# A change to a kernel

A Trainium2 kernel in raw Bass for eight cores. Each change is traced through the code before it is run; then its result is given, and at the end why.

## The inputs

The reference program's inputs, by name, type and shape, before any split over the cores:

~~~text
x: float32 [16, 512, 256]
adj: float32 [16, 512, 512]
nodemask: float32 [16, 512]
L0_gnn_Wq_w: float32 [256, 256]
L0_gnn_Wq_b: float32 [256]
L0_gnn_Wk_w: float32 [256, 256]
L0_gnn_Wk_b: float32 [256]
L0_gnn_Wv_w: float32 [256, 256]
L0_gnn_Wv_b: float32 [256]
L1_gnn_Wqk: float32 [256, 512]
L1_gnn_Wv: float32 [256, 256]
~~~

## The kernel

This version passes the check below. Parts that the changes do not touch are left out, as marked.

~~~python
from contextlib import ExitStack
import numpy as np
import concourse.bass as bass
from concourse import mybir
F32 = mybir.dt.float32
F32R = mybir.dt.float32r
ALU = mybir.AluOpType
ACT = mybir.ActivationFunctionType
AX_X = mybir.AxisListType.X
CORES = 8
P = 128
LN_EPS = 1e-5
DMA = 16
class Graph:
    def __init__(self, number):
        self.number = number
    def count(self, per, k):
        return self.number * per + k
def graph_layers_kernel(nc, x, adj, adjT, nodemask, wq_cols, wk, wvT, bv, wqkT, wv1, out):
    B, N, D = x.shape
    T = N // P
    KD = D // P
    VC = D + 2
    C_BK = KD * (D + 1)
    C_MASK = C_BK + KD
    INV_SCALE = 1.0 / float(D) ** 0.5
    WARM_UPS = 19
# ... lines 28 to 32 left out
    first, second = Graph(0), Graph(1)
    with ExitStack() as ctx:
        def sb(name, shape, dt=F32):
            return ctx.enter_context(nc.sbuf_tensor(name, shape, dt))
        def sem(name):
            return ctx.enter_context(nc.semaphore(name))
        def f32(t):
            return t.bitcast(F32)
        ps = ctx.enter_context(nc.psum_tensor("ps", [P, 8, 512], F32))
        BANK_WARM, BANK_BIAS, BANK_BQBK, BANK_M0, BANK_M1 = 5, 4, 0, 6, 1
        BANK_TR = 0
        BANK_SPROJ = (2, 6)
        BANK_S2PROJ = (6, 2)
        BANK_V = (4, 5, 6, 7)
        BANK_S = (2, 3, 4, 5)
        BANK_PV = (0, 2, 3, 1)
        BANK_S2 = ((4, 5, 6, 7), (5, 6, 0, 2))
        BANK_V2 = ((4, 1, 3, 2), (5, 6, 4, 0))
        BANK_SMALL = 7
        m1_psum_rows = ps[:, BANK_M1, :].rearrange("p (k d) -> p k d", k=KD)
        def small(n, col, width):
            at = n.number * 256 + col
            return ps[:, BANK_SMALL, at:at + width]
        MAX_COL, SUM_COL = P, P + 8
        def score_bank(t):
            return ps[:, BANK_S[t]]
        def v2_tile(n, t):
            return ps[:, BANK_V2[n.number][t], 0:D]
        ident, ones, neg_half = sb("ident", [P, P]), sb("ones", [P, P]), sb("neg_half", [P, T])
        wk_sb, wq_sb = sb("wk_sb", [P, KD * D]), sb("wq_sb", [P, C_MASK + B * T])
        wk_rows = wk_sb[:].rearrange("p (k d) -> p k d", k=KD)
        wq_bq = wq_sb[:, 0:C_BK].rearrange("p (k d) -> p k d", k=KD)
        bk_col, mask_col = wq_sb[:, C_BK:C_MASK], wq_sb[:, C_MASK:C_MASK + B * T]
        mask_scaled = sb("mask_scaled", [P, B, T])
        bqbk_1, bqbk_col = sb("bqbk_1", [P, 1]), sb("bqbk_col", [P, 1])
        wvT_sb, wqkT_sb, wv1_sb = sb("wvT_sb", [P, KD, D]), sb("wqkT_sb", [P, 2 * KD, D]), sb("wv1_sb", [P, KD, D])
        bv_all = sb("bv_all", [P, D])
        M0h, M0l = sb("M0h", [P, KD, D], F32R), sb("M0l", [P, KD, D], F32R)
        wqkh, wqkl = sb("wqkh", [P, 2 * KD, D], F32R), sb("wqkl", [P, 2 * KD, D], F32R)
        M1h, M1l = sb("M1h", [P, KD, D], F32R), sb("M1l", [P, KD, D], F32R)
        Wvh, Wvl = sb("Wvh", [P, KD, VC], F32R), sb("Wvl", [P, KD, VC], F32R)
        W1h, W1l = sb("W1h", [P, KD, D], F32R), sb("W1l", [P, KD, D], F32R)
        sbias, bqbk = sb("sbias", [P, KD]), sb("bqbk", [P, 1])
        x_in = [sb(f"x_in{i}", [P, T, D]) for i in range(B)]
        adjT_in = [sb(f"adjT_in{i}", [P, T, N]) for i in range(B)]
        adj_in = [sb(f"adj_in{i}", [P, T, N]) for i in range(B)]
        mask_all = [sb(f"mask_all{i}", [P, N]) for i in range(B)]
        x1 = [sb(f"x1_{i}", [P, T, D]) for i in range(B)]
        hT = [(sb(f"hTh{i}", [P, KD, N], F32R), sb(f"hTl{i}", [P, KD, N], F32R)) for i in range(B)]
        h2T = [(sb("h2Th0", [P, KD, N], F32R), sb("h2Tl0", [P, KD, N], F32R)), hT[0]]
        soft = [sb(f"soft{i}", [P, T]) for i in range(B)]
        xn, xn2 = sb("xn", [P, T, D]), sb("xn2", [P, T, D])
# ... lines 85 to 87 left out
        e_row = sb("e_row", [P, T])
# ... lines 89 to 96 left out
        w_products = sb("w_products", [P, T, N])
        w_log = [sb(f"w_log{i}", [P, T]) for i in range(B)]
        max4, neg_max4, neg_max = sb("max4", [T, 1]), sb("neg_max4", [T, P]), sb("neg_max", [P, 1])
        w_exp, w_sum, w_inv = sb("w_exp", [P, T]), sb("w_sum", [P, 1]), sb("w_inv", [P, 1])
        sv = sb("sv", [P, T, D])
        x_landed = [[sem(f"x_landed0{part}") for part in "ab"], [sem("x_landed1")]]
        adjT_landed = [sem(f"adjT_landed{i}") for i in range(B)]
        adj_landed = [sem(f"adj_landed{i}") for i in range(B)]
        mask_landed = [sem(f"mask_landed{i}") for i in range(B)]
        w0_landed, wqk_landed = sem("w0_landed"), sem("wqk_landed")
        wv_landed, wv1_landed, bv_landed = sem("wv_landed"), sem("wv1_landed"), sem("bv_landed")
        ones_ready, const_ready, v_ones = sem("ones_ready"), sem("const_ready"), sem("v_ones")
        mask_ready, bqbk_ready = sem("mask_ready"), sem("bqbk_ready")
        m0_psum, m0h_ready, m0_ready = sem("m0_psum"), sem("m0h_ready"), sem("m0_ready")
        wvh_ready, wvcol_ready, wv_ready = sem("wvh_ready"), sem("wvcol_ready"), sem("wv_ready")
        bias_psum, bias_ready = sem("bias_psum"), sem("bias_ready")
        wqkh_ready, wqkl_ready = sem("wqkh_ready"), sem("wqkl_ready")
        m1_psum, m1h_ready, m1_ready = sem("m1_psum"), sem("m1h_ready"), sem("m1_ready")
        w1h_ready, w1_ready = sem("w1h_ready"), sem("w1_ready")
# ... lines 116 to 121 left out
        v_psum, vh_ready, vl_ready, e_ready = sem("v_psum"), sem("vh_ready"), sem("vl_ready"), sem("e_ready")
# ... lines 123 to 136 left out
        y_by_pool, y_by_dve, stored = sem("y_by_pool"), sem("y_by_dve"), sem("stored")
        X_PARTS, HALVES, TILES1 = (slice(0, 2), slice(2, 4)), (1, 0), (2, 3, 0, 1)
        DVE_XN1 = T - 1
        ACT_XN2 = T // 2
        block = ctx.enter_context(nc.Block())
        @block.sync
        def _(sp):
            sp.dma_start(x_in[0][:, X_PARTS[1]], x_rows[0][:, X_PARTS[1]]).then_inc(x_landed[0][1], DMA)
            sp.wait_ge(const_ready, 3)
            sp.dma_start(wq_sb[:], wq_cols).then_inc(w0_landed, DMA)
            sp.wait_ge(x_landed[0][1], DMA)
            sp.dma_start(wvT_sb[:], wvT.rearrange("(k p) d -> p k d", p=P)).then_inc(wv_landed, DMA)
            sp.dma_start(x_in[1][:], x_rows[1]).then_inc(x_landed[1][0], DMA)
            sp.dma_start(wqkT_sb[:], wqkT.rearrange("(k p) d -> p k d", p=P)).then_inc(wqk_landed, DMA)
            sp.dma_start(bv_all[:], bv.rearrange("(a d) -> a d", a=1).to_broadcast([P, D])).then_inc(bv_landed, DMA)
            sp.dma_start(adjT_in[0][:], adjT_rows[0]).then_inc(adjT_landed[0], DMA)
            for i in range(B):
                if i > 0:
                    sp.dma_start(wv1_sb[:], wv1.rearrange("(k p) d -> p k d", p=P)).then_inc(wv1_landed, DMA)
                    sp.dma_start(adjT_in[i][:], adjT_rows[i]).then_inc(adjT_landed[i], DMA)
                sp.dma_start(mask_all[i][:], nodemask[i:i + 1, :].to_broadcast([P, N])).then_inc(mask_landed[i], DMA)
                sp.dma_start(adj_in[i][:], adj_rows[i]).then_inc(adj_landed[i], DMA)
            stores = 0
            def store(n, tiles):
                sp.dma_start(out_rows[n.number, :, tiles], x1[n.number][:, tiles]).then_inc(stored, DMA)
                return stores + 1
            for tiles in slice(0, 2), slice(2, 3), slice(3, 4):
                sp.wait_ge(y_by_pool, tiles.stop)
                stores = store(first, tiles)
            for tiles in slice(0, 2), slice(2, 3), slice(3, 4):
                sp.wait_ge(y_by_dve, tiles.stop)
                stores = store(second, tiles)
            sp.wait_ge(stored, stores * DMA)
        @block.gpsimd
        def _(pool):
            def power(ve, rstd, var_sem, var_done, rstd_sem):
                pool.wait_ge(var_sem, var_done)
                nc.gpsimd.tensor_tensor(rstd[:], ve[:], neg_half[:], ALU.pow).then_inc(rstd_sem, 1)
            def power_half(half, tiles):
                pool.wait_ge(var1_half, half + 1)
                nc.gpsimd.tensor_tensor(rstd1[:, tiles], ve1[:, tiles], neg_half[:, tiles], ALU.pow).then_inc(rstd1_half, 1)
            def add_value_bias(n):
                nc.gpsimd.tensor_tensor(x_in[n.number][:], x_in[n.number][:],
                                        bv_all[:].rearrange("p (o d) -> p o d", o=1).to_broadcast([P, T, D]),
                                        ALU.add).then_inc(xbv_ready, 1)
            def mask_adjacency(n):
                pool.wait_ge(adj_landed[n.number], DMA)
                pool.wait_ge(mask_landed[n.number], DMA)
                for t in range(T):
                    adj_t = adj_in[n.number][:, t]
                    nc.gpsimd.tensor_tensor(adj_t, adj_t, mask_all[n.number][:], ALU.mult).then_inc(adjm_ready, 1)
            def add_residual(n, t):
                pool.wait_ge(sv_ready, t + 1)
                x1_t = x1[n.number][:, t]
                nc.gpsimd.tensor_tensor(x1_t, sv[:, t], x1_t, ALU.add).then_inc(y_by_pool, 1)
            nc.gpsimd.memset(ones[:], 1.0).then_inc(ones_ready, 1)
            nc.gpsimd.memset(ident[:], 0.0).then_inc(const_ready, 1)
            nc.gpsimd.memset(neg_half[:], -0.5).then_inc(const_ready, 1)
            pool.wait_ge(const_ready, 2)
            nc.gpsimd.affine_select(out=ident[:], in_=ident[:], compare_op=ALU.not_equal, fill=1.0, base=0,
                                    pattern=[[-1, P]], channel_multiplier=1).then_inc(const_ready, 1)
            for half, part in enumerate(HALVES):
                power_half(half, X_PARTS[part])
            power(ve1, rstd1, var1, 1, rstd1_ready)
            pool.wait_ge(bv_landed, DMA)
            pool.wait_ge(xn_by_dve, DVE_XN1)
            pool.wait_ge(xn_by_act, T - DVE_XN1)
            pool.wait_ge(wqkl_ready, 1)
            add_value_bias(first)
            pool.wait_ge(xn_by_act, T - DVE_XN1 + T)
            add_value_bias(second)
            power(ve2, rstd2, var2, 1, rstd2_ready)
            pool.wait_ge(xn2_by_dve, T - ACT_XN2)
            mask_adjacency(first)
            mask_adjacency(second)
            power(ve2, rstd2, var2, 2, rstd2_ready)
            for t in range(T):
                add_residual(first, t)
        @block.scalar
        def _(act):
            def normalise1(n, t):
                act.wait_ge(nmr1_ready, n.count(1, 1))
                nc.scalar.activation(xn[:, t], x_in[n.number][:, t], ACT.Identity, bias=nmr1[:, t:t + 1],
                                     scale=rstd1[:, t:t + 1]).then_inc(xn_by_act, 1)
            def normalise2(n):
                act.wait_ge(nmr2_ready, n.count(1, 1))
                for t in range(ACT_XN2):
                    nc.scalar.activation(xn2[:, t], x1[n.number][:, t], ACT.Identity, bias=nmr2[:, t:t + 1],
                                         scale=rstd2[:, t:t + 1]).then_inc(xn2_by_act, 1)
            def hT_high(n, k):
                act.wait_ge(hT_psum, n.count(KD, k + 1))
                nc.scalar.activation(hT[n.number][0][:, k], ps[:, BANK_TR + k], ACT.Relu).then_inc(hTh_ready, 1)
            def sT_high(n, k):
                act.wait_ge(sT_psum, n.count(KD, k + 1))
                nc.scalar.activation(sTh[:, k], ps[:, BANK_SPROJ[n.number] + k], ACT.Identity, bias=sbias[:, k:k + 1]
                                     ).then_inc(sTh_ready, 1)
            def v_high(n, pair):
                act.wait_ge(v_psum, n.count(T, 2 * pair + 2))
                tiles, banks = slice(2 * pair, 2 * pair + 2), slice(BANK_V[2 * pair], BANK_V[2 * pair] + 2)
                nc.scalar.activation(vh[:, tiles, 0:D], ps[:, banks, 0:D], ACT.Identity).then_inc(vh_ready, 1)
            def exp_scores(n, t):
                act.wait_ge(s_psum, n.count(T, t + 1))
                act.wait_ge(e_ready, n.count(2, t // 2 + 1))
                nc.scalar.activation(score_bank(t), score_bank(t), ACT.Exp, bias=e_row[:, t:t + 1]).then_inc(exp_ready, 1)
            def P_high(n, t):
                act.wait_ge(p_ready, n.count(T, t + 1))
                nc.scalar.activation(Ph[:, t], score_bank(t), ACT.Identity).then_inc(ph_ready, 1)
            def h2T_high(n, k):
                act.wait_ge(h2T_psum, n.count(KD, k + 1))
                nc.scalar.activation(h2T[n.number][0][:, k], ps[:, BANK_TR + k], ACT.Relu).then_inc(h2Th_ready, 1)
            def s2T_high(n, k):
                act.wait_ge(s2T_psum, n.count(KD, k + 1))
                nc.scalar.activation(s2Th[:, k], ps[:, BANK_S2PROJ[n.number] + k], ACT.Identity).then_inc(s2Th_ready, 1)
            def exp_w(n):
                act.wait_ge(negmax_ready, n.count(1, 1))
                nc.scalar.activation(w_exp[:], w_log[n.number][:], ACT.Exp, bias=neg_max[:], accum_out=w_sum[:]
                                     ).then_inc(wexp_ready, 1)
            def softmax(n):
                act.wait_ge(winv_ready, n.count(1, 1))
                nc.scalar.activation(soft[n.number][:], w_exp[:], ACT.Copy, scale=w_inv[:]).then_inc(soft_ready, 1)
            def softmax_v(n, t):
                act.wait_ge(soft_ready, n.count(1, 1))
                act.wait_ge(v2_psum[n.number], t + 1)
                nc.scalar.activation(sv[:, t], v2_tile(n, t), ACT.Copy, scale=soft[n.number][:, t:t + 1]
                                     ).then_inc(sv_ready, 1)
            nc.scalar.dma_start(x_in[0][:, X_PARTS[0]], x_rows[0][:, X_PARTS[0]]).then_inc(x_landed[0][0], DMA)
            act.wait_ge(const_ready, 3)
            nc.scalar.dma_start(wk_sb[:], wk).then_inc(w0_landed, DMA)
            normalise1(first, TILES1[3])
            act.wait_ge(m0_psum, 1)
            nc.scalar.activation(M0h[:], ps[:, BANK_M0:BANK_M0 + KD, 0:D], ACT.Identity).then_inc(m0h_ready, 1)
            hT_high(first, 0)
            hT_high(first, 1)
            act.wait_ge(wv_landed, DMA)
            nc.scalar.activation(Wvh[:, :, 0:D], wvT_sb[:], ACT.Identity).then_inc(wvh_ready, 1)
            act.wait_ge(bias_ready, 1)
            sT_high(first, 0)
            sT_high(first, 1)
            act.wait_ge(wqk_landed, DMA)
            nc.scalar.activation(wqkh[:], wqkT_sb[:], ACT.Identity).then_inc(wqkh_ready, 1)
            normalise1(second, 0)
            v_high(first, 0)
            normalise1(second, 1)
# ... lines 280 to 291 left out
            P_high(first, 3)
            act.wait_ge(m1_psum, 1)
            nc.scalar.activation(M1h[:], m1_psum_rows, ACT.Identity).then_inc(m1h_ready, 1)
            sT_high(second, 0)
            sT_high(second, 1)
# ... lines 297 to 326 left out
        def _(dve):
            def stats(n, t):
                nc.vector.bn_stats(st1[:, t], x_in[n.number][:, t]).then_inc(stats1, 1)
            def variance(st, mom, ve, stats_sem, stats_done, mom_sem, mom_done, var_sem):
                dve.wait_ge(stats_sem, stats_done)
                nc.vector.tensor_tensor(mom[:, 0], st[:, :, 1], st[:, :, 4], ALU.add).then_inc(mom_sem, 1)
                nc.vector.tensor_tensor(mom[:, 1], st[:, :, 1], st[:, :, 4], ALU.subtract).then_inc(mom_sem, 1)
                nc.vector.scalar_tensor_tensor(out=mom[:, 2], in0=st[:, :, 2], scalar=D * LN_EPS, in1=st[:, :, 5],
                                               op0=ALU.add, op1=ALU.add).then_inc(mom_sem, 1)
                dve.wait_ge(mom_sem, mom_done + 2)
                nc.vector.scalar_tensor_tensor(out=mom[:, 3], in0=mom[:, 1], scalar=0.25, in1=mom[:, 1],
                                               op0=ALU.mult, op1=ALU.mult).then_inc(mom_sem, 1)
                dve.wait_ge(mom_sem, mom_done + 4)
                nc.vector.scalar_tensor_tensor(out=ve, in0=mom[:, 2], scalar=1.0 / D, in1=mom[:, 3],
                                               op0=ALU.mult, op1=ALU.add).then_inc(var_sem, 1)
            def variance1_half(half, tiles):
                variance(st1[:, tiles], mom1[:, :, tiles], ve1[:, tiles], stats1, 2 * half + 2, moments1, 4 * half, var1_half)
            def variance1_second():
                variance(st1[:], mom1[:], ve1[:], stats1, 2 * T, moments1, 8, var1)
            def variance2(n):
                variance(st2[:], mom2[:], ve2[:], stats2, n.count(T, T), moments2, 4 * n.number, var2)
            def neg_mean_rstd(mom, rstd, nmr, rstd_sem, rstd_done, nmr_sem):
                dve.wait_ge(rstd_sem, rstd_done)
                nc.vector.scalar_tensor_tensor(out=nmr[:], in0=mom[:, 0], scalar=-0.5, in1=rstd[:],
                                               op0=ALU.mult, op1=ALU.mult).then_inc(nmr_sem, 1)
            def normalise2(n):
                dve.wait_ge(nmr2_ready, n.count(1, 1))
                for t in range(ACT_XN2, T):
                    nc.vector.tensor_scalar(xn2[:, t], x1[n.number][:, t], rstd2[:, t:t + 1], nmr2[:, t:t + 1],
                                            ALU.mult, ALU.add).then_inc(xn2_by_dve, 1)
            def relu_low(high, low, k, high_sem, low_sem, n):
                dve.wait_ge(high_sem, n.count(KD, k + 1))
                nc.vector.scalar_tensor_tensor(out=low[:, k], in0=ps[:, BANK_TR + k], scalar=0.0, in1=f32(high[:, k]),
                                               op0=ALU.max, op1=ALU.subtract).then_inc(low_sem, 1)
            def hT_low(n, k):
                relu_low(*hT[n.number], k, hTh_ready, hTl_ready, n)
            def h2T_low(n, k):
                relu_low(*h2T[n.number], k, h2Th_ready, h2Tl_ready, n)
            def sT_low(n, k):
                dve.wait_ge(sTh_ready, n.count(KD, k + 1))
                nc.vector.scalar_tensor_tensor(out=sTl[:, k], in0=ps[:, BANK_SPROJ[n.number] + k], scalar=sbias[:, k:k + 1],
                                               in1=f32(sTh[:, k]), op0=ALU.add, op1=ALU.subtract
                                               ).then_inc(sTl_ready, 1)
            def s2T_low(n, k):
                dve.wait_ge(s2Th_ready, n.count(KD, k + 1))
                nc.vector.tensor_tensor(s2Tl[:, k], ps[:, BANK_S2PROJ[n.number] + k], f32(s2Th[:, k]), ALU.subtract
                                        ).then_inc(s2Tl_ready, 1)
            def v_low(n, pair):
                tiles, banks = slice(2 * pair, 2 * pair + 2), slice(BANK_V[2 * pair], BANK_V[2 * pair] + 2)
                dve.wait_ge(vh_ready, n.count(2, pair + 1))
                nc.vector.tensor_tensor(vl[:, tiles], ps[:, banks, 0:D], f32(vh[:, tiles, 0:D]), ALU.subtract
                                        ).then_inc(vl_ready, 1)
                nc.vector.tensor_scalar(e_row[:, tiles], ps[:, banks, D], bqbk[:], None, ALU.add).then_inc(e_ready, 1)
            def weigh(n, t):
                dve.wait_ge(exp_ready, n.count(T, t + 1))
                if t == 0:
                    dve.wait_ge(adjT_landed[n.number], DMA)
                nc.vector.tensor_tensor(score_bank(t), score_bank(t), adjT_in[n.number][:, t], ALU.mult).then_inc(p_ready, 1)
            def P_low(n, t):
                dve.wait_ge(ph_ready, n.count(T, t + 1))
                nc.vector.tensor_tensor(Pl[:, t], score_bank(t), f32(Ph[:, t]), ALU.subtract).then_inc(pl_ready, 1)
            def residual(n, t):
                bank = BANK_PV[t]
                dve.wait_ge(pv_psum, n.count(T, t + 1))
                nc.vector.reciprocal(row_inv[:, t:t + 1], ps[:, bank, D:D + 1]).then_inc(inv_ready, 1)
                dve.wait_ge(inv_ready, n.count(T, t + 1))
                dve.wait_ge(xbv_ready, n.count(1, 1))
                nc.vector.scalar_tensor_tensor(out=x1[n.number][:, t], in0=ps[:, bank, 0:D],
                                               scalar=row_inv[:, t:t + 1], in1=x_in[n.number][:, t],
                                               op0=ALU.mult, op1=ALU.add).then_inc(x1_ready, 1)
                dve.wait_ge(x1_ready, n.count(T, t + 1))
                nc.vector.bn_stats(st2[:, t], x1[n.number][:, t]).then_inc(stats2, 1)
            def row_score(n, t):
                dve.wait_ge(s2_psum, n.count(T, t + 1))
                dve.wait_ge(adjm_ready, n.count(T, t + 1))
                dve.wait_ge(mask_ready, 1)
                nc.vector.tensor_tensor_reduce(out=w_products[:, t], in0=ps[:, BANK_S2[n.number][t]],
                                               in1=adj_in[n.number][:, t], scale=mask_scaled[:, n.number, t:t + 1], scalar=0.0,
                                               op0=ALU.mult, op1=ALU.add, accum_out=w_log[n.number][:, t:t + 1]
                                               ).then_inc(w_ready, 1)
            def tile_maxima(n):
                dve.wait_ge(wlogT_psum, n.count(1, 1))
                nc.vector.tensor_reduce(max4[:], small(n, 0, P)[0:T], AX_X, ALU.max).then_inc(max4_ready, 1)
                dve.wait_ge(max4_ready, n.count(1, 1))
                nc.vector.tensor_scalar(neg_max4[:], small(n, 0, P)[0:T], max4[:], -1.0, ALU.max, ALU.mult
                                        ).then_inc(negmax4_ready, 1)
            def maximum(n):
                dve.wait_ge(max_psum, n.count(1, 1))
                nc.vector.tensor_reduce(neg_max[:], small(n, MAX_COL, T), AX_X, ALU.min).then_inc(negmax_ready, 1)
            def inverse_sum(n):
                dve.wait_ge(sum_psum, n.count(1, 1))
                nc.vector.reciprocal(w_inv[:], small(n, SUM_COL, 1)).then_inc(winv_ready, 1)
# ... lines 419 to 422 left out
            def normalise_first(t):
                nc.vector.tensor_scalar(xn[:, t], x_in[0][:, t], mean1[:, t:t + 1], rstd1[:, t:t + 1],
                                        ALU.subtract, ALU.mult).then_inc(xn_by_dve, 1)
            for half, part in enumerate(HALVES):
                tiles = X_PARTS[part]
                dve.wait_ge(x_landed[0][part], DMA)
                for t in range(tiles.start, tiles.stop):
                    stats(first, t)
                variance1_half(half, tiles)
                nc.vector.tensor_scalar(mean1[:, tiles], mom1[:, 0, tiles], 0.5, None, ALU.mult).then_inc(mean1_ready, 1)
            dve.wait_ge(rstd1_half, 1)
            dve.wait_ge(mean1_ready, 2)
            normalise_first(TILES1[0])
            normalise_first(TILES1[1])
            dve.wait_ge(rstd1_half, 2)
            nc.vector.scalar_tensor_tensor(out=nmr1[:, TILES1[3]:TILES1[3] + 1], in0=mom1[:, 0, TILES1[3]:TILES1[3] + 1],
                                           scalar=-0.5, in1=rstd1[:, TILES1[3]:TILES1[3] + 1],
                                           op0=ALU.mult, op1=ALU.mult).then_inc(nmr1_ready, 1)
            normalise_first(TILES1[2])
            dve.wait_ge(m0h_ready, 1)
            nc.vector.tensor_tensor(M0l[:], ps[:, BANK_M0:BANK_M0 + KD, 0:D], f32(M0h[:]), ALU.subtract
                                    ).then_inc(m0_ready, 1)
            hT_low(first, 0)
            hT_low(first, 1)
            dve.wait_ge(w0_landed, 2 * DMA)
            nc.vector.tensor_tensor(bqbk_1[:], bk_col[:, 1:2], wq_bq[:, 1, D:D + 1], ALU.mult).then_inc(bqbk_ready, 1)
            dve.wait_ge(m0_psum, 1)
            nc.vector.tensor_copy(Wvh[:, :, D], ps[:, BANK_M0:BANK_M0 + KD, D]).then_inc(wvcol_ready, 1)
            dve.wait_ge(bqbk_ready, 1)
            nc.vector.scalar_tensor_tensor(out=bqbk_col[:], in0=wq_bq[:, 0, D:D + 1], scalar=bk_col[:, 0:1],
                                           in1=bqbk_1[:], op0=ALU.mult, op1=ALU.add).then_inc(bqbk_ready, 1)
            dve.wait_ge(wvcol_ready, 1)
            nc.vector.tensor_tensor(Wvl[:, :, D], ps[:, BANK_M0:BANK_M0 + KD, D], f32(Wvh[:, :, D]), ALU.subtract
                                    ).then_inc(wv_ready, 1)
            dve.wait_ge(bias_psum, 1)
            nc.vector.tensor_copy(sbias[:], ps[:, BANK_BIAS, 0:KD]).then_inc(bias_ready, 1)
            dve.wait_ge(wvh_ready, 1)
            nc.vector.tensor_tensor(Wvl[:, :, 0:D], wvT_sb[:], f32(Wvh[:, :, 0:D]), ALU.subtract).then_inc(wv_ready, 1)
            dve.wait_ge(x_landed[1][0], DMA)
            stats(second, 0)
            stats(second, 1)
            stats(second, 2)
            stats(second, 3)
            dve.wait_ge(bias_psum, 2)
            nc.vector.tensor_copy(bqbk[:], ps[:, BANK_BQBK, 0:1]).then_inc(bias_ready, 1)
            variance1_second()
            sT_low(first, 0)
            neg_mean_rstd(mom1, rstd1, nmr1, rstd1_ready, 1, nmr1_ready)
            sT_low(first, 1)
            dve.wait_ge(wqkh_ready, 1)
            nc.vector.tensor_tensor(wqkl[:], wqkT_sb[:], f32(wqkh[:]), ALU.subtract).then_inc(wqkl_ready, 1)
            v_low(first, 0)
            v_low(first, 1)
            weigh(first, 0)
# ... lines 477 to 485 left out
            dve.wait_ge(m1h_ready, 1)
            nc.vector.tensor_tensor(M1l[:], m1_psum_rows, f32(M1h[:]), ALU.subtract).then_inc(m1_ready, 1)
            sT_low(second, 0)
            sT_low(second, 1)
            for t in range(T):
                residual(first, t)
            variance2(first)
            dve.wait_ge(wv1_landed, DMA)
            nc.vector.tensor_copy(W1h[:], wv1_sb[:]).then_inc(w1h_ready, 1)
            v_low(second, 0)
# ... lines 496 to 513 left out
            dve.wait_ge(w1h_ready, 1)
            nc.vector.tensor_tensor(W1l[:], wv1_sb[:], f32(W1h[:]), ALU.subtract).then_inc(w1_ready, 1)
            row_score(first, 0)
            neg_mean_rstd(mom2, rstd2, nmr2, rstd2_ready, 2, nmr2_ready)
# ... lines 518 to 534 left out
            for t in range(T):
                dve.wait_ge(v2_psum[second.number], t + 1)
                x1_t = x1[second.number][:, t]
                nc.vector.scalar_tensor_tensor(out=x1_t, in0=v2_tile(second, t), scalar=soft[second.number][:, t:t + 1],
                                               in1=x1_t, op0=ALU.mult, op1=ALU.add).then_inc(y_by_dve, 1)
        @block.tensor
        def _(pe):
            HIGH, LOW = 0, 1
            def accumulate(out_ap, pairs, begins=True, ends=True):
                for i, (stationary, moving) in enumerate(pairs):
                    mm = nc.tensor.matmul(out_ap, stationary, moving, start=begins and i == 0,
                                          stop=ends and i == len(pairs) - 1)
                return mm
            def transposed(src, done):
                for k in range(KD):
                    for t in range(T):
                        mm = nc.tensor.transpose(ps[:, BANK_TR + k, t * P:(t + 1) * P], src[:, t, k * P:(k + 1) * P],
                                                 ident[:])
                    mm.then_inc(done, 1)
            def transpose_first_h():
                for i, t in enumerate(TILES1):
                    if i < DVE_XN1:
                        pe.wait_ge(xn_by_dve, i + 1)
                    else:
                        pe.wait_ge(xn_by_act, i + 1 - DVE_XN1)
                    for k in range(KD):
                        mm = nc.tensor.transpose(ps[:, BANK_TR + k, t * P:(t + 1) * P], xn[:, t, k * P:(k + 1) * P],
                                                 ident[:])
                        if i == T - 1:
                            mm.then_inc(hT_psum, 1)
            def transpose_second_h():
                pe.wait_ge(xn_by_act, T - DVE_XN1 + T)
                transposed(xn, hT_psum)
            def transpose_h2(n):
                pe.wait_ge(xn2_by_act, n.count(ACT_XN2, ACT_XN2))
                pe.wait_ge(xn2_by_dve, n.count(T - ACT_XN2, T - ACT_XN2))
                transposed(xn2, h2T_psum)
            def project(n, weight, h, bank, high_sem, low_sem, done, by_block):
                (wh, wl), (hh, hl) = weight, h
                def high(k, q, **ends):
                    cols = slice(k * P, (k + 1) * P)
                    accumulate(ps[:, bank + k], [(wh[:, q, cols], hh[:, q]), (wl[:, q, cols], hh[:, q])],
                               begins=q == 0, ends=False)
                def low(k):
                    cols = slice(k * P, (k + 1) * P)
                    accumulate(ps[:, bank + k], [(wh[:, q, cols], hl[:, q]) for q in range(KD)], begins=False
                               ).then_inc(done, 1)
                if by_block:
                    pe.wait_ge(high_sem, n.count(KD, 2))
                    for k in range(KD):
                        high(k, 0)
                        high(k, 1)
                        if k == 0:
                            pe.wait_ge(low_sem, n.count(KD, 2))
                        low(k)
                    return
                pe.wait_ge(high_sem, n.count(KD, 1))
                for k in range(KD):
                    high(k, 0)
                pe.wait_ge(high_sem, n.count(KD, 2))
                for k in range(KD):
                    high(k, 1)
                pe.wait_ge(low_sem, n.count(KD, 2))
                for k in range(KD):
                    low(k)
            def values(n, t):
                rows_t = slice(t * P, (t + 1) * P)
                hh, hl = hT[n.number]
                accumulate(ps[:, BANK_V[t], 0:VC],
                           [pair for q in range(KD) for pair in ((hh[:, q, rows_t], Wvh[:, q]),
                                                                 (hh[:, q, rows_t], Wvl[:, q]),
                                                                 (hl[:, q, rows_t], Wvh[:, q]))]).then_inc(v_psum, 1)
            def scores(n, t):
                rows_t = slice(t * P, (t + 1) * P)
                hh, hl = hT[n.number]
                if t == 0:
                    pe.wait_ge(sTh_ready, n.count(KD, KD))
                    pe.wait_ge(sTl_ready, n.count(KD, 1))
                    accumulate(ps[:, BANK_S[t]], [(sTh[:, q, rows_t], h[:, q]) for q in range(KD) for h in (hh, hl)],
                               ends=False)
                    pe.wait_ge(sTl_ready, n.count(KD, KD))
                    accumulate(ps[:, BANK_S[t]], [(sTl[:, q, rows_t], hh[:, q]) for q in range(KD)], begins=False
                               ).then_inc(s_psum, 1)
                    return
                if t == 2:
                    pe.wait_ge(e_ready, n.count(2, 1))
                accumulate(ps[:, BANK_S[t]],
                           [pair for q in range(KD) for pair in ((sTh[:, q, rows_t], hh[:, q]),
                                                                 (sTh[:, q, rows_t], hl[:, q]),
                                                                 (sTl[:, q, rows_t], hh[:, q]))]).then_inc(s_psum, 1)
            def high_rows(n, t):
                rows_t = slice(t * P, (t + 1) * P)
                bank = ps[:, BANK_PV[t], 0:VC]
                for j in range(T):
                    if t == 0:
                        pe.wait_ge(ph_ready, n.count(T, j + 1))
                    accumulate(bank, [(Ph[:, j, rows_t], vh[:, j])], begins=j == 0, ends=False)
                    accumulate(bank[:, 0:D], [(Ph[:, j, rows_t], vl[:, j])], begins=False, ends=False)
            def low_rows(n, t):
                rows_t = slice(t * P, (t + 1) * P)
                bank = ps[:, BANK_PV[t], 0:VC]
                for j in range(T):
                    if t == 0:
                        pe.wait_ge(pl_ready, n.count(T, j + 1))
                    mm = accumulate(bank, [(Pl[:, j, rows_t], vh[:, j])], begins=False, ends=j == T - 1)
                mm.then_inc(pv_psum, 1)
            def weighted_values(n, last_bank_sem):
                pe.wait_ge(vl_ready, n.count(2, 2))
                high_rows(n, 0)
                pe.wait_ge(pl_ready, n.count(T, 1))
                high_rows(n, 1)
                low_rows(n, 0)
                low_rows(n, 1)
                high_rows(n, 2)
                low_rows(n, 2)
                pe.wait_ge(last_bank_sem, 1)
                high_rows(n, 3)
                low_rows(n, 3)
            def scores2(n, tiles):
                hh, hl = h2T[n.number]
                waits = tiles[0] == 0
                for q in range(KD):
                    if waits:
# ... lines 658 to 664 left out
                    for t in tiles:
# ... lines 666 to 668 left out
                        if q == KD - 1:
                            mm.then_inc(s2_psum, 1)
            def values2(n, t):
                rows_t = slice(t * P, (t + 1) * P)
                hh, hl = h2T[n.number]
                accumulate(v2_tile(n, t),
                           [pair for q in range(KD) for pair in ((hh[:, q, rows_t], W1h[:, q]),
                                                                 (hh[:, q, rows_t], W1l[:, q]),
                                                                 (hl[:, q, rows_t], W1h[:, q]))]).then_inc(v2_psum[n.number], 1)
            def values2_beside(n, t, between):
                rows_t = slice(t * P, (t + 1) * P)
                hh, hl = h2T[n.number]
                for q in range(KD):
                    mm = accumulate(v2_tile(n, t), [(hh[:, q, rows_t], W1h[:, q]), (hh[:, q, rows_t], W1l[:, q]),
                                                    (hl[:, q, rows_t], W1h[:, q])], begins=q == 0, ends=q == KD - 1)
                    if q == 0:
                        between()
                mm.then_inc(v2_psum[n.number], 1)
            def log_weights_transposed(n):
                pe.wait_ge(w_ready, n.count(T, T))
                nc.tensor.transpose(small(n, 0, P)[0:T], w_log[n.number][:], ident[:]).then_inc(wlogT_psum, 1)
            def maxima_to_all(n):
                pe.wait_ge(negmax4_ready, n.count(1, 1))
                nc.tensor.transpose(small(n, MAX_COL, T), neg_max4[:], ident[0:T, 0:T]).then_inc(max_psum, 1)
            def sum_to_all(n):
                pe.wait_ge(wexp_ready, n.count(1, 1))
                nc.tensor.matmul(small(n, SUM_COL, 1), ones[:], w_sum[:], start=True, stop=True).then_inc(sum_psum, 1)
            def warm_up(times):
                for _ in range(times):
                    nc.tensor.matmul(ps[:, BANK_WARM, 0:P], ones[:], ones[:], start=True, stop=True)
            pe.wait_ge(ones_ready, 1)
            warm_up(WARM_UPS)
            pe.wait_ge(w0_landed, 2 * DMA)
            for k in range(KD):
                mm = accumulate(ps[:, BANK_M0 + k, 0:D + 1],
                                [(wk_rows[:, q, k * P:(k + 1) * P], wq_bq[:, q]) for q in range(KD)])
            mm.then_inc(m0_psum, 1)
            pe.wait_ge(const_ready, 3)
            transpose_first_h()
            def score_bias():
                for k in range(KD):
                    mm = accumulate(ps[:, BANK_BIAS, k:k + 1],
                                    [(wq_bq[:, q, k * P:(k + 1) * P], bk_col[:, q:q + 1]) for q in range(KD)])
                mm.then_inc(bias_psum, 1)
            def project_s(n):
                project(n, (M0h, M0l), hT[n.number], BANK_SPROJ[n.number], hTh_ready, hTl_ready, sT_psum,
                        n is second)
            def project_s2(n):
                project(n, (M1h, M1l), h2T[n.number], BANK_S2PROJ[n.number], h2Th_ready, h2Tl_ready, s2T_psum,
                        True)
            score_bias()
            pe.wait_ge(m0_ready, 1)
            project_s(first)
            pe.wait_ge(bqbk_ready, 2)
            nc.tensor.matmul(ps[:, BANK_BQBK, 0:1], ones[:], bqbk_col[:], start=True, stop=True
                             ).then_inc(bias_psum, 1)
            pe.wait_ge(wv_ready, 2)
            pe.wait_ge(bias_ready, 1)
            values(first, 0)
            values(first, 1)
            values(first, 2)
            values(first, 3)
            scores(first, 0)
            scores(first, 1)
            pe.wait_ge(bias_ready, 2)
            transpose_second_h()
            scores(first, 2)
            scores(first, 3)
            pe.wait_ge(e_ready, 2)
            project_s(second)
            pe.wait_ge(wqkl_ready, 1)
            for k in range(KD):
                cols = slice(k * P, (k + 1) * P)
                mm = accumulate(m1_psum_rows[:, k],
                                [pair for q in range(KD) for pair in ((wqkh[:, KD + q, cols], wqkh[:, q]),
                                                                      (wqkh[:, KD + q, cols], wqkl[:, q]),
                                                                      (wqkl[:, KD + q, cols], wqkh[:, q]))])
            mm.then_inc(m1_psum, 1)
            pe.wait_ge(v_ones, 1)
            weighted_values(first, m1_ready)
# ... lines 749 to 758 left out
            scores(second, 3)
            pe.wait_ge(e_ready, second.count(2, 2))
            project_s2(first)
            weighted_values(second, m1_ready)
# ... lines 763 to 785 left out
def kernel(x, adj, nodemask, L0_gnn_Wq_w, L0_gnn_Wq_b, L0_gnn_Wk_w, L0_gnn_Wk_b, L0_gnn_Wv_w, L0_gnn_Wv_b,
# ... lines 787 to 789 left out
    def by_partition(a):
        return np.swapaxes(np.reshape(a, (-1, P, a.shape[-1])), 0, 1)
    graphs = x.shape[0] // CORES
    wq_bq = np.concatenate([by_partition(L0_gnn_Wq_w), by_partition(L0_gnn_Wq_b[:, None])], axis=2)
# ... lines 794 to 802 left out
        wq_cols = np.concatenate([np.reshape(a, (P, -1)) for a in (wq_bq, bk, mask)], axis=1)
# ... lines 804 to 807 left out
    ins = [nc.dram_tensor(name, a.shape, F32, kind="ExternalInput").ap() for name, a in in_maps[0].items()]
    out = nc.dram_tensor("out", in_maps[0]["x"].shape, F32, kind="ExternalOutput").ap()
# ... lines 810 to 813 left out
~~~

## The check

Each version is built for the chip and then run in the instruction-level simulator with its race detector on. The run must end, and the outputs must be finite and agree with the reference within bounds. A version can fail by a data race, a semaphore race, a deadlock, NaN or inf, wrong values, a read of memory that it has not written, or a refusal by the build. The simulator fills memory that was never written with NaN and refuses most reads of bytes that still belong to an earlier tile.

## Change 1, to the kernel above

~~~diff
--- before.py
+++ after.py
@@ -39,7 +39,7 @@
         def f32(t):
             return t.bitcast(F32)
         ps = ctx.enter_context(nc.psum_tensor("ps", [P, 8, 512], F32))
-        BANK_WARM, BANK_BIAS, BANK_BQBK, BANK_M0, BANK_M1 = 5, 4, 0, 6, 1
+        BANK_WARM, BANK_BIAS, BANK_BQBK, BANK_M0, BANK_M1 = 5, 4, 5, 6, 1
         BANK_TR = 0
         BANK_SPROJ = (2, 6)
         BANK_S2PROJ = (6, 2)
@@ -103,7 +103,7 @@
         adjT_landed = [sem(f"adjT_landed{i}") for i in range(B)]
         adj_landed = [sem(f"adj_landed{i}") for i in range(B)]
         mask_landed = [sem(f"mask_landed{i}") for i in range(B)]
-        w0_landed, wqk_landed = sem("w0_landed"), sem("wqk_landed")
+        wq_landed, wk_landed, wqk_landed = sem("wq_landed"), sem("wk_landed"), sem("wqk_landed")
         wv_landed, wv1_landed, bv_landed = sem("wv_landed"), sem("wv1_landed"), sem("bv_landed")
         ones_ready, const_ready, v_ones = sem("ones_ready"), sem("const_ready"), sem("v_ones")
         mask_ready, bqbk_ready = sem("mask_ready"), sem("bqbk_ready")
@@ -143,7 +143,7 @@
         def _(sp):
             sp.dma_start(x_in[0][:, X_PARTS[1]], x_rows[0][:, X_PARTS[1]]).then_inc(x_landed[0][1], DMA)
             sp.wait_ge(const_ready, 3)
-            sp.dma_start(wq_sb[:], wq_cols).then_inc(w0_landed, DMA)
+            sp.dma_start(wq_sb[:], wq_cols).then_inc(wq_landed, DMA)
             sp.wait_ge(x_landed[0][1], DMA)
             sp.dma_start(wvT_sb[:], wvT.rearrange("(k p) d -> p k d", p=P)).then_inc(wv_landed, DMA)
             sp.dma_start(x_in[1][:], x_rows[1]).then_inc(x_landed[1][0], DMA)
@@ -223,6 +223,9 @@
                 for t in range(ACT_XN2):
                     nc.scalar.activation(xn2[:, t], x1[n.number][:, t], ACT.Identity, bias=nmr2[:, t:t + 1],
                                          scale=rstd2[:, t:t + 1]).then_inc(xn2_by_act, 1)
+            def M0_high(k):
+                act.wait_ge(m0_psum, k + 1)
+                nc.scalar.activation(M0h[:, k], ps[:, BANK_M0 + k, 0:D], ACT.Identity).then_inc(m0h_ready, 1)
             def hT_high(n, k):
                 act.wait_ge(hT_psum, n.count(KD, k + 1))
                 nc.scalar.activation(hT[n.number][0][:, k], ps[:, BANK_TR + k], ACT.Relu).then_inc(hTh_ready, 1)
@@ -261,12 +264,12 @@
                                      ).then_inc(sv_ready, 1)
             nc.scalar.dma_start(x_in[0][:, X_PARTS[0]], x_rows[0][:, X_PARTS[0]]).then_inc(x_landed[0][0], DMA)
             act.wait_ge(const_ready, 3)
-            nc.scalar.dma_start(wk_sb[:], wk).then_inc(w0_landed, DMA)
+            nc.scalar.dma_start(wk_sb[:], wk).then_inc(wk_landed, DMA)
             normalise1(first, TILES1[3])
-            act.wait_ge(m0_psum, 1)
-            nc.scalar.activation(M0h[:], ps[:, BANK_M0:BANK_M0 + KD, 0:D], ACT.Identity).then_inc(m0h_ready, 1)
             hT_high(first, 0)
+            M0_high(0)
             hT_high(first, 1)
+            M0_high(1)
             act.wait_ge(wv_landed, DMA)
             nc.scalar.activation(Wvh[:, :, 0:D], wvT_sb[:], ACT.Identity).then_inc(wvh_ready, 1)
             act.wait_ge(bias_ready, 1)
@@ -358,6 +361,10 @@
                 dve.wait_ge(high_sem, n.count(KD, k + 1))
                 nc.vector.scalar_tensor_tensor(out=low[:, k], in0=ps[:, BANK_TR + k], scalar=0.0, in1=f32(high[:, k]),
                                                op0=ALU.max, op1=ALU.subtract).then_inc(low_sem, 1)
+            def M0_low(k):
+                dve.wait_ge(m0h_ready, k + 1)
+                nc.vector.tensor_tensor(M0l[:, k], ps[:, BANK_M0 + k, 0:D], f32(M0h[:, k]), ALU.subtract
+                                        ).then_inc(m0_ready, 1)
             def hT_low(n, k):
                 relu_low(*hT[n.number], k, hTh_ready, hTl_ready, n)
             def h2T_low(n, k):
@@ -439,18 +446,17 @@
                                            scalar=-0.5, in1=rstd1[:, TILES1[3]:TILES1[3] + 1],
                                            op0=ALU.mult, op1=ALU.mult).then_inc(nmr1_ready, 1)
             normalise_first(TILES1[2])
-            dve.wait_ge(m0h_ready, 1)
-            nc.vector.tensor_tensor(M0l[:], ps[:, BANK_M0:BANK_M0 + KD, 0:D], f32(M0h[:]), ALU.subtract
-                                    ).then_inc(m0_ready, 1)
-            hT_low(first, 0)
-            hT_low(first, 1)
-            dve.wait_ge(w0_landed, 2 * DMA)
+            dve.wait_ge(wq_landed, DMA)
             nc.vector.tensor_tensor(bqbk_1[:], bk_col[:, 1:2], wq_bq[:, 1, D:D + 1], ALU.mult).then_inc(bqbk_ready, 1)
-            dve.wait_ge(m0_psum, 1)
-            nc.vector.tensor_copy(Wvh[:, :, D], ps[:, BANK_M0:BANK_M0 + KD, D]).then_inc(wvcol_ready, 1)
             dve.wait_ge(bqbk_ready, 1)
             nc.vector.scalar_tensor_tensor(out=bqbk_col[:], in0=wq_bq[:, 0, D:D + 1], scalar=bk_col[:, 0:1],
                                            in1=bqbk_1[:], op0=ALU.mult, op1=ALU.add).then_inc(bqbk_ready, 1)
+            hT_low(first, 0)
+            M0_low(0)
+            M0_low(1)
+            hT_low(first, 1)
+            dve.wait_ge(m0_psum, KD)
+            nc.vector.tensor_copy(Wvh[:, :, D], ps[:, BANK_M0:BANK_M0 + KD, D]).then_inc(wvcol_ready, 1)
             dve.wait_ge(wvcol_ready, 1)
             nc.vector.tensor_tensor(Wvl[:, :, D], ps[:, BANK_M0:BANK_M0 + KD, D], f32(Wvh[:, :, D]), ALU.subtract
                                     ).then_inc(wv_ready, 1)
@@ -569,7 +575,7 @@
                 pe.wait_ge(xn2_by_act, n.count(ACT_XN2, ACT_XN2))
                 pe.wait_ge(xn2_by_dve, n.count(T - ACT_XN2, T - ACT_XN2))
                 transposed(xn2, h2T_psum)
-            def project(n, weight, h, bank, high_sem, low_sem, done, by_block):
+            def project(n, weight, h, bank, high_sem, low_sem, done, by_block, weight_sem=None):
                 (wh, wl), (hh, hl) = weight, h
                 def high(k, q, **ends):
                     cols = slice(k * P, (k + 1) * P)
@@ -588,12 +594,12 @@
                             pe.wait_ge(low_sem, n.count(KD, 2))
                         low(k)
                     return
-                pe.wait_ge(high_sem, n.count(KD, 1))
-                for k in range(KD):
-                    high(k, 0)
-                pe.wait_ge(high_sem, n.count(KD, 2))
-                for k in range(KD):
-                    high(k, 1)
+                for q in range(KD):
+                    if weight_sem is not None:
+                        pe.wait_ge(weight_sem, q + 1)
+                    pe.wait_ge(high_sem, n.count(KD, q + 1))
+                    for k in range(KD):
+                        high(k, q)
                 pe.wait_ge(low_sem, n.count(KD, 2))
                 for k in range(KD):
                     low(k)
@@ -698,30 +704,27 @@
                     nc.tensor.matmul(ps[:, BANK_WARM, 0:P], ones[:], ones[:], start=True, stop=True)
             pe.wait_ge(ones_ready, 1)
             warm_up(WARM_UPS)
-            pe.wait_ge(w0_landed, 2 * DMA)
+            pe.wait_ge(wq_landed, DMA)
             for k in range(KD):
-                mm = accumulate(ps[:, BANK_M0 + k, 0:D + 1],
-                                [(wk_rows[:, q, k * P:(k + 1) * P], wq_bq[:, q]) for q in range(KD)])
-            mm.then_inc(m0_psum, 1)
+                mm = accumulate(ps[:, BANK_BIAS, k:k + 1],
+                                [(wq_bq[:, q, k * P:(k + 1) * P], bk_col[:, q:q + 1]) for q in range(KD)])
+            mm.then_inc(bias_psum, 1)
             pe.wait_ge(const_ready, 3)
             transpose_first_h()
-            def score_bias():
-                for k in range(KD):
-                    mm = accumulate(ps[:, BANK_BIAS, k:k + 1],
-                                    [(wq_bq[:, q, k * P:(k + 1) * P], bk_col[:, q:q + 1]) for q in range(KD)])
-                mm.then_inc(bias_psum, 1)
-            def project_s(n):
+            pe.wait_ge(bqbk_ready, 2)
+            nc.tensor.matmul(ps[:, BANK_BQBK, 0:1], ones[:], bqbk_col[:], start=True, stop=True
+                             ).then_inc(bias_psum, 1)
+            pe.wait_ge(wk_landed, DMA)
+            for k in range(KD):
+                accumulate(ps[:, BANK_M0 + k, 0:D + 1],
+                           [(wk_rows[:, q, k * P:(k + 1) * P], wq_bq[:, q]) for q in range(KD)]).then_inc(m0_psum, 1)
+            def project_s(n, weight_sem=None):
                 project(n, (M0h, M0l), hT[n.number], BANK_SPROJ[n.number], hTh_ready, hTl_ready, sT_psum,
-                        n is second)
+                        n is second, weight_sem)
             def project_s2(n):
                 project(n, (M1h, M1l), h2T[n.number], BANK_S2PROJ[n.number], h2Th_ready, h2Tl_ready, s2T_psum,
                         True)
-            score_bias()
-            pe.wait_ge(m0_ready, 1)
-            project_s(first)
-            pe.wait_ge(bqbk_ready, 2)
-            nc.tensor.matmul(ps[:, BANK_BQBK, 0:1], ones[:], bqbk_col[:], start=True, stop=True
-                             ).then_inc(bias_psum, 1)
+            project_s(first, m0_ready)
             pe.wait_ge(wv_ready, 2)
             pe.wait_ge(bias_ready, 1)
             values(first, 0)
~~~

### Trace

**1. Hunks, in order.**
- `BANK_BQBK` goes from 0 to 5. Bank 5 is also `BANK_WARM`, `BANK_V[1]` and `BANK_S[3]`.
- `w0_landed` is split into `wq_landed` and `wk_landed`. The SP load of `wq_sb` and the ACT load of `wk_sb` each increment their own by 16.
- ACT gains `M0_high(k)`: reads bank 6+k, writes `M0h[:, k]`, increments `m0h_ready`. The order becomes hT 0, M0 0, hT 1, M0 1.
- DVE gains `M0_low(k)`, which increments `m0_ready` per k. The `bqbk_1`/`bqbk_col` operations move ahead of `hT_low(first, 0)`. The `Wvh` column copy waits for `m0_psum` at KD = 2.
- `project` takes `weight_sem` and loops over q with waits q+1.
- PE: score bias first (bank 4), then transposes (banks 0, 1), then the bqbk matmul (bank 5), then M0 (banks 6, 7) with one `m0_psum` increment per k, then `project_s(first, m0_ready)`.

**2. Load semaphores.** The bias matmuls read only `wq_bq` and `bk_col`, both inside `wq_sb`, after `pe.wait_ge(wq_landed, DMA)`. M0 reads `wk_rows` after `pe.wait_ge(wk_landed, DMA)` and `wq_bq` under the earlier wait. DVE reads `bk_col` and `wq_bq` after its own wait on `wq_landed`. Each semaphore has one DMA of 16, so 16 means all landed. The mask computation's lines are left out, so nothing is claimed about them.

**3. Do the reordered waits form a cycle?** PE needs `bqbk_ready` 2 after the transposes. DVE reaches both increments after `normalise_first(TILES1[2])` with waits on `wq_landed` and `bqbk_ready` 1 only. The transposes need three `xn_by_dve` and one `xn_by_act`. ACT's one needs `nmr1_ready`, which DVE issues before that third normalise. None of these wait for M0 or hT. After that M0 runs, ACT proceeds with `hT_psum` 1, `m0_psum` 1, `hT_psum` 2, `m0_psum` 2, and DVE follows with `hTh_ready` 1, `m0h_ready` 1, `m0h_ready` 2, `hTh_ready` 2. No wait closes back on itself.

**4. Is M0 complete when projected?** Trip q = 0 waits for `m0_ready` 1 and `hTh_ready` 1, then reads `wh[:, 0]`, `wl[:, 0]`, `hh[:, 0]`. `M0_low(0)` wrote the low part after `m0h_ready` 1, so `M0h[:, 0]` is finished too. Trip q = 1 waits for 2 and 2. The low trips wait for `hTl_ready` 2. Accumulation begins only at q = 0 in each of banks 2 and 3, so each group has its own bank. `project_s(second)` uses the same weights later on PE, after those waits. The operands stay of the kind the engines took before: PSUM source, one SBUF input on DVE, F32R destination.

**5. Do engines meet in banks 6 and 7, or 0 and 1?** `M0_high(0)` reads bank 6 after `m0_psum` 1 while PE may write bank 7; these are different banks. `M0_low(0)` on bank 6 can run beside `hT_high(first, 1)` on bank 1 or `M0_high(1)` on bank 7. `M0_low(1)` follows `m0h_ready` 2. The `Wvh` column copy over banks 6 and 7 comes after DVE has waited for both ACT reads. `values(first, 2)` and `(first, 3)` overwrite banks 6 and 7 after `wv_ready` 2, whose first increment is attached to the last column read. `hT_low(first, k)` waits for the ACT read of its own bank. These banks are ordered.

**6. Bank 4.** The score bias writes columns 0 and 1 and increments `bias_psum` to 1. DVE copies `sbias` and increments `bias_ready` to 1. `values(first, 0)` is behind `pe.wait_ge(bias_ready, 1)`, so bank 4 is released before it is overwritten.

**7. Bank 5: who reads the bqbk result, and who writes there next?** The writes by `warm_up` precede the bqbk matmul on PE. The Trainium skill's TensorE page states that matmuls start and complete in program order, so those do not disturb it. The matmul writes `ps[:, 5, 0:1]` and brings `bias_psum` to 2.

The reader is `nc.vector.tensor_copy(bqbk[:], ps[:, BANK_BQBK, 0:1])`, incrementing `bias_ready` to 2. On DVE it stands after the `Wvl[:, :, 0:D]` subtraction, after `dve.wait_ge(x_landed[1][0], DMA)`, and after four `stats(second, t)`.

The next writer is `values(first, 1)`, with output `ps[:, BANK_V[1], 0:VC]`, that is bank 5, columns 0 to 257. It includes column 0, and its `start` overwrites.

**8. Does a wait put that write after the read?** PE waits ahead of it are `project_s(first)`'s `m0_ready`, `hTh_ready` and `hTl_ready`, then `wv_ready` 2 and `bias_ready` 1. Every DVE increment among these comes earlier on DVE than the bqbk copy:
- `m0_ready` and `hTl_ready` come from the M0 and hT low parts.
- `wv_ready` reaches 2 at the `Wvl[:, :, 0:D]` subtraction.
- `bias_ready` reaches 1 at the `sbias` copy.

`values(first, 0)` and `values(first, 1)` contain no wait. The wait that would cover the read, `pe.wait_ge(bias_ready, 2)`, stands after `scores(first, 1)` and before `transpose_second_h()`. It protected bank 0, where the result used to lie. ACT adds no path: its `hTh_ready` increments come before the copy and do not depend on it.

So once `wv_ready` is 2, PE may write bank 5 while DVE still has the second graph's load wait and four statistics ahead of the read. A write before the read leaves a value-projection element in `bqbk`. A write during the read is TensorE and VectorE in one bank and the same quadrants, which the skill's PSUM page gives as a collision. Both forms have the same unordered pair.

**9. Remaining semaphores.** `m0_psum`, `bias_psum`, `m0h_ready` and `m0_ready` each have increments from one engine, attached to ordered instructions, and none is cleared in the printed lines. `bias_psum` 1 can only be the bias group, which PE issues first. No ambiguous increment appears here.

**10. Weighing.** The reordering of M0, the split loads and the per-q projection hold up. The fault is the bank move: the read of `ps[:, 5, 0:1]` and the write by `values(first, 1)` have no order on any schedule. Wrong `bqbk` values would follow from the same pair, but the race detector should report the pair first. The forecast is a data race in PSUM bank 5.

Verdict before the run: it fails with a data race (chance of passing: 3 in 100).

### Result

The version failed with a data race.

~~~text
PsumBankConflict: PSUM bank conflict (core 0): PE WRITE(ps) and the earlier DVE READ(ps) both use PSUM bank 5, partitions 0-31, and nothing orders them: the earlier instruction is DVE instruction #39 and engine PE is only synchronized with DVE instructions through #34.
Prior Instruction I-323 : DVE TensorCopy wait:S[bias_psum]>=2 out=[dt.float32@bqbk_set:[[1, 128], [1, 1]]] in=[dt.float32@ps_set+2560:[[4096, 128], [1, 1]]]  update:S[bias_ready]++1
Current Instruction I-627 :  PE Matmult out=[dt.float32@ps_set+2560:[[4096, 128], [1, 258]]] in=[dt.float32r@Wvh_set:[[516, 128], [1, 258]], dt.float32r@hTh0_set+128:[[1024, 128], [1, 128]]] start_tensor_calc=True stop_tensor_calc=False tile_size=(128, 128) tile_position=(0, 0) 
~~~

## Trying a fix

Steps 7 and 8 found this. PE I-627 is `values(first, 1)` writing bank 5; DVE I-323, instruction #39, reads `bqbk`; `wv_ready` synchronizes only through #34, `Wvl[:, :, 0:D]`. Repair: read before #34, and make PE wait for `bias_ready` 2 before `values`, avoiding the second-graph load.

~~~diff
--- before.py
+++ after.py
@@ -463,4 +463,6 @@
             dve.wait_ge(bias_psum, 1)
             nc.vector.tensor_copy(sbias[:], ps[:, BANK_BIAS, 0:KD]).then_inc(bias_ready, 1)
+            dve.wait_ge(bias_psum, 2)
+            nc.vector.tensor_copy(bqbk[:], ps[:, BANK_BQBK, 0:1]).then_inc(bias_ready, 1)
             dve.wait_ge(wvh_ready, 1)
             nc.vector.tensor_tensor(Wvl[:, :, 0:D], wvT_sb[:], f32(Wvh[:, :, 0:D]), ALU.subtract).then_inc(wv_ready, 1)
@@ -470,6 +472,4 @@
             stats(second, 2)
             stats(second, 3)
-            dve.wait_ge(bias_psum, 2)
-            nc.vector.tensor_copy(bqbk[:], ps[:, BANK_BQBK, 0:1]).then_inc(bias_ready, 1)
             variance1_second()
             sT_low(first, 0)
@@ -727,5 +727,5 @@
             project_s(first, m0_ready)
             pe.wait_ge(wv_ready, 2)
-            pe.wait_ge(bias_ready, 1)
+            pe.wait_ge(bias_ready, 2)
             values(first, 0)
             values(first, 1)
~~~

`bias_ready` 2 now follows the read of bank 5, and PE waits for it before any `values(first, t)`. The count stays two. PE issues the bqbk matmul before M0, so the moved DVE wait closes no cycle, and ACT still needs only count 1 for `sbias`. The remaining risk is a later fault, hidden until now, in lines that are left out; the printed bank reuse looks ordered. Chance of passing: 91 in 100.

The patched version passed the check.

The pass confirms that the read of bank 5 is now ordered before `values(first, 1)`; the patched version was not run on a chip. The patch cures the fault and keeps the bank move. The moved copy already precedes the second `wv_ready` increment, so raising the PE wait states that order outright. The moved copy and the raised wait were not tested apart. The later `pe.wait_ge(bias_ready, 2)` is redundant and could go; even before the patch, the `sTl_ready` waits in `scores(first, 0)` stood ahead of it and covered the read.

## Why change 1 failed

A PSUM bank that TensorE writes and VectorE reads needs a wait between the two where they touch the same quadrant; the PSUM page says to guard it with a semaphore by bank and quadrant, or more simply by bank. Before the change, `pe.wait_ge(bias_ready, 2)` stood ahead of `transpose_second_h()`, the next writer of bank 0, and guarded the old place, as did the `sTl_ready` waits in `scores(first, 0)`: DVE signals them after the `bqbk` copy. Both stand after `values(first, 1)`.

On a chip (not run) PE may write bank 5 before or during the read. The PSUM page says a TensorE write against a VectorE read on one bank and quadrant returns wrong data and raises an error; a write finished earlier replaces column 0, so `bqbk` is wrong.

The trace in hindsight. The forecast was right, by the real cause. Steps 7 and 8 decided it, and their finding holds. Step 8 names only `pe.wait_ge(bias_ready, 2)` as covering the read and misses that `scores(first, 0)` waits for `sTl_ready`, which covers it earlier, though still after `values(first, 1)`. Step 9's `bias_psum` order rests on PE completing matmuls in program order, which the TensorE page states. Steps 3 to 6 found the other moves sound; the patched version keeps the M0 reordering, split loads and per-q waits, and its pass supports their order in the simulator. Step 2 left the mask computation open because its lines are not printed; the pass reported no fault there.

To carry over. When a PSUM result moves to another bank, list that bank's next writer and, where it runs on another engine than the reader, check that a wait ahead of it covers the result's last read; a wait that guarded the old bank may stand too late.
